# A change to a kernel

A Trainium2 kernel in raw Bass. Each change is traced through the code before it is run; then its result is given, and at the end why.

## The inputs

From the reference program:

~~~python
kernel_name = 'mk_flamingo_gated_d1_seqx_r4_5b3756'
~~~

The reference program's inputs, by name, type and shape:

~~~text
x: float32 [8, 256, 1024]
ctx_4096: float32 [8, 256, 1024]
g_xattn: float32 [1]
g_ffn: float32 [1]
L0_ffn_gate_w: float32 [2752, 1024]
L0_ffn_up_w: float32 [2752, 1024]
L0_ffn_down_w: float32 [1024, 2752]
L0_ffn_gate_w_scale: float32 []
L0_ffn_up_w_scale: float32 []
L0_ffn_down_w_scale: float32 []
L0_ffn_gate_in_scale: float32 []
L0_ffn_up_in_scale: float32 []
L0_ffn_down_in_scale: float32 []
~~~

## The kernel

This version passes the check below.

~~~python
from contextlib import ExitStack
import concourse.bass as bass
from concourse import mybir
P = 128
BATCH, SEQ, DIM, INNER = 8, 256, 1024, 2752
TT = SEQ // P
KD = DIM // P
HALVES = DIM // 512
PAIRS = -(-INNER // 256)
KI = 2 * PAIRS
TAIL = INNER - (PAIRS - 1) * 256
DTAIL = INNER - (KI - 1) * P
FULL = PAIRS - 1
EPS = 1e-5
FP8_MAX = 448.0
MIN_NORMAL = 2.0 ** -6
ROUND = 2.0 ** 20
SCORE_SCALE = float(SEQ) ** -0.5
WARM = (56, 20, 150)
def gated_xattn_ffn(nc, x, ctx, ctx_t, scalars, gate_main, gate_tail, up_main, up_tail,
                    down_main, down_tail, out):
    f32, bf16, u16 = mybir.dt.float32, mybir.dt.bfloat16, mybir.dt.uint16
    ALU, ACT, AX = mybir.AluOpType, mybir.ActivationFunctionType, mybir.AxisListType
    es = ExitStack()
    with es:
        def sb(name, shape, dt):
            return es.enter_context(nc.sbuf_tensor(name, shape, dt))
        def ps(name):
            return es.enter_context(nc.psum_tensor(name, [P, 512], f32))
        def sem(name):
            return es.enter_context(nc.semaphore(name))
        w_gate = sb("w_gate", [P, PAIRS, KD, 256], bf16)
        w_up = sb("w_up", [P, PAIRS, KD, 256], bf16)
        w_down = sb("w_down", [P, KI, DIM], bf16)
        hq = sb("hq", [P, KI, SEQ], bf16)
        qT = sb("qT", [P, 2, KD, SEQ], bf16)
        xs = [sb(f"x_row{i}", [P, TT, DIM], f32) for i in range(2)]
        ctx_sb = sb("ctx_sb", [P, TT, DIM], f32)
        ctxT = sb("ctxT", [P, KD, SEQ], f32)
        lnT = sb("lnT", [P, KD, SEQ], f32)
        z = lnT[:, :, :].rearrange("p (s a) n -> p s (a n)", s=2)
        qrow = sb("qrow", [P, 2, DIM], bf16)
        stage = qrow[:, :, :].rearrange("p a n -> p (a n)").bitcast(f32).rearrange("p (s n) -> p s n", s=2)
        probs = stage[:, 1, :].rearrange("p (t c) -> p t c", t=TT)
        zmag = sb("zmag", [P, 2, DIM], bf16)
        act_sb = sb("act_sb", [P, 2, 512], f32)
        hmag = sb("hmag", [P, 2, 512], bf16)
        ident = sb("ident", [P, P], f32)
        ident_b = sb("ident_b", [P, P], bf16)
        sc = sb("sc", [P, 8], f32)
        fac = sb("fac", [P, 8], f32)
        stats = sb("stats", [P, TT, HALVES, 6], f32)
        mv = sb("mv", [P, TT, 2], f32)
        veps = sb("veps", [P, TT], f32)
        rstd = sb("rstd", [P, TT], f32)
        nhalf = sb("nhalf", [P, TT], f32)
        nm = sb("nm", [P, TT], f32)
        rs2 = sb("rs2", [P, TT, 2], f32)
        nm2 = sb("nm2", [P, TT, 2], f32)
        rs2r = sb("rs2r", [P, TT, 2], f32)
        nm2r = sb("nm2r", [P, TT, 2], f32)
        mx = sb("mx", [P, TT], f32)
        nmx = sb("nmx", [P, TT], f32)
        den = sb("den", [P, TT], f32)
        rden = sb("rden", [P, TT], f32)
        ps_gate = [ps("ps_gate0"), ps("ps_gate1")]
        ps_up = [ps("ps_up0"), ps("ps_up1")]
        ps_down = [ps("ps_down0"), ps("ps_down1")]
        ps_misc = [ps("ps_misc0"), ps("ps_misc1")]
        s_scal = sem("scalars_loaded")
        s_x = [[sem(f"x_loaded{i}_{t}") for t in range(TT)] for i in range(2)]
        s_ctx = sem("ctx_loaded")
        s_ctxt = sem("ctxT_loaded")
        s_wgu = [sem(f"gate_up_weights{p}") for p in range(PAIRS)]
        s_wd = [sem(f"down_weights{h}") for h in range(2)]
        s_store = [sem(f"out_stored{t}") for t in range(TT)]
        s_pad = sem("padding_zeroed")
        s_ident = sem("identity_zeroed")
        s_const = sem("constants_ready")
        s_tanh = sem("tanh_ready")
        s_fac = sem("factors_ready")
        s_var = sem("variance_ready")
        s_rstd = sem("rstd_ready")
        s_nm1 = sem("norm1_ready")
        s_staged = sem("ln_staged")
        s_lnx = sem("ln_transposed")
        s_lne = sem("lnT_written")
        s_score = sem("scores_done")
        s_max = sem("max_ready")
        s_exp = sem("exp_done")
        s_prob = sem("probs_ready")
        s_att = sem("attended")
        s_x1 = sem("x1_ready")
        s_nm2 = sem("norm2_ready")
        s_zmag = sem("scaled_z_ready")
        s_z = sem("z_ready")
        s_q = sem("q_ready")
        s_qx = sem("q_transposed")
        s_qe = sem("qT_written")
        s_gate = sem("gate_done")
        s_up = sem("up_done")
        s_silu = sem("silu_done")
        s_h = sem("hidden_made")
        s_hq = sem("hidden_quantised")
        s_down = sem("down_done")
        s_out = sem("out_ready")
        s_dve = sem("dve_chain")
        NG = TT * HALVES
        NJ = 2 * TT
        def first(b):
            return isinstance(b, int) and b == 0
        block = es.enter_context(nc.Block())
        @block.sync
        def _(sp):
            sp.dma_start(sc[:, :], scalars.to_broadcast([P, 8])).then_inc(s_scal, 16)
            def load_x(a, t, odd):
                sp.dma_start(xs[odd][:, t, :], x[bass.ds(a, 1), t * P:(t + 1) * P, :].rearrange("o p n -> p (o n)"))\
                    .then_inc(s_x[odd][t], 16)
            def load_ctxt(a):
                sp.dma_start(ctxT[:, :, :], ctx_t[bass.ds(a, 1), :, :, :].rearrange("o p k n -> p (o k) n"))\
                    .then_inc(s_ctxt, 16)
            def load_ctx(a):
                sp.dma_start(ctx_sb[:, :, :], ctx[bass.ds(a, 1), :, :].rearrange("o (t p) n -> p (o t) n", p=P))\
                    .then_inc(s_ctx, 16)
            def store(b, t, odd):
                sp.wait_ge(s_out, NG * b + HALVES * (t + 1))
                sp.dma_start(out[bass.ds(b, 1), t * P:(t + 1) * P, :].rearrange("o p n -> p (o n)"), xs[odd][:, t, :])\
                    .then_inc(s_store[t], 16)
            def row(b, odd, following):
                if following:
                    sp.wait_ge(s_score, TT * b + 2 * TT)
                    load_ctxt(b + 2)
                    sp.wait_ge(s_att, NG * b + 2 * NG)
                    load_ctx(b + 2)
                for t in range(TT):
                    store(b, t, odd)
                    if following:
                        sp.wait_ge(s_store[t], 16 * b + 16)
                        load_x(b + 2, t, odd)
            for t in range(TT):
                load_x(0, t, 0)
            load_ctxt(0)
            load_ctx(0)
            for t in range(TT):
                load_x(1, t, 1)
            sp.wait_ge(s_score, TT)
            load_ctxt(1)
            sp.wait_ge(s_att, NG)
            load_ctx(1)
            with sp.Fori(0, BATCH - 3, 2) as b:
                row(b, 0, True)
                row(b + 1, 1, True)
            row(BATCH - 2, 0, False)
            row(BATCH - 1, 1, False)
            for t in range(TT):
                sp.wait_ge(s_store[t], 16 * BATCH)
        @block.gpsimd
        def _(pool):
            pool.memset(w_down[DTAIL:P, KI - 1, :], 0.0).then_inc(s_pad, 1)
            pool.wait_ge(s_pad, 1)
            pool.memset(nhalf[:, :], -0.5).then_inc(s_const, 1)
            pool.memset(ident[:, :], 0.0).then_inc(s_ident, 1)
            pool.memset(ident_b[:, :], 0.0).then_inc(s_ident, 1)
            pool.wait_ge(s_const, 1)
            pool.wait_ge(s_ident, 2)
            for m in (ident, ident_b):
                pool.affine_select(out=m[:, :], in_=m[:, :], compare_op=ALU.not_equal, fill=1.0,
                                   base=0, pattern=[[-1, P]], channel_multiplier=1).then_inc(s_const, 1)
            def inverse_root(n, t):
                pool.wait_ge(s_var, n + 1)
                pool.tensor_tensor(rstd[:, t:t + 1], veps[:, t:t + 1], nhalf[:, t:t + 1], ALU.pow)\
                    .then_inc(s_rstd, 1)
            def load_pair(p):
                pool.dma_start(w_gate[:, p, :, :], gate_main[:, p, :, :]).then_inc(s_wgu[p], 16)
                pool.dma_start(w_up[:, p, :, :], up_main[:, p, :, :]).then_inc(s_wgu[p], 16)
            load_pair(0)
            load_pair(1)
            for t in range(TT):
                inverse_root(t, t)
            for p in range(2, FULL):
                load_pair(p)
            pool.dma_start(w_gate[:, FULL, :, 0:TAIL], gate_tail).then_inc(s_wgu[FULL], 16)
            pool.dma_start(w_up[:, FULL, :, 0:TAIL], up_tail).then_inc(s_wgu[FULL], 16)
            for t in range(TT):
                inverse_root(TT + t, t)
            half = KI // 2
            pool.dma_start(w_down[:, 0:half, :], down_main[:, 0:half, :]).then_inc(s_wd[0], 16)
            pool.dma_start(w_down[:, half:KI - 1, :], down_main[:, half:KI - 1, :]).then_inc(s_wd[1], 16)
            pool.dma_start(w_down[0:DTAIL, KI - 1, :], down_tail).then_inc(s_wd[1], 16)
            with pool.Fori(1, BATCH) as a:
                for n in range(2 * TT):
                    inverse_root(2 * TT * a + n, n % TT)
        @block.scalar
        def _(act):
            act.wait_ge(s_scal, 16)
            act.activation(fac[:, 0:2], sc[:, 0:2], ACT.Tanh).then_inc(s_tanh, 1)
            def ln_stage(a, i, odd):
                t, h = divmod(i, HALVES)
                if h == 0:
                    act.wait_ge(s_nm1, TT * a + t + 1)
                if i >= 2:
                    act.wait_ge(s_lnx, NG * a + i - 1)
                act.activation(stage[:, i % 2, :], xs[odd][:, t, h * 512:(h + 1) * 512], ACT.Identity,
                               bias=nm[:, t:t + 1], scale=rstd[:, t:t + 1]).then_inc(s_staged, 1)
            def ln_evac(a, i):
                t, h = divmod(i, HALVES)
                act.wait_ge(s_lnx, NG * a + i + 1)
                act.activation(lnT[:, 4 * h:4 * h + 4, t * P:(t + 1) * P],
                               ps_misc[i % 2][:, :].rearrange("p (k n) -> p k n", n=P), ACT.Copy)\
                    .then_inc(s_lne, 1)
            def exps(a):
                for t in range(TT):
                    act.wait_ge(s_max, TT * a + t + 1)
                    act.activation(probs[:, t, :], ps_misc[t][:, 0:SEQ], ACT.Exp, bias=nmx[:, t:t + 1],
                                   scale=SCORE_SCALE, accum_out=den[:, t:t + 1]).then_inc(s_exp, 1)
            def make_z(a, j, odd):
                w, t = divmod(j, TT)
                if w == 0:
                    act.wait_ge(s_nm2, TT * a + t + 1)
                if j >= 2:
                    act.wait_ge(s_q, NJ * a + j - 1)
                act.activation(zmag[:, j % 2, :], xs[odd][:, t, :], ACT.Identity,
                               bias=nm2r[:, t, w:w + 1], scale=rs2r[:, t, w:w + 1]).then_inc(s_zmag, 1)
                act.activation(z[:, j % 2, :], xs[odd][:, t, :], ACT.Identity,
                               bias=nm2[:, t, w:w + 1], scale=rs2[:, t, w:w + 1]).then_inc(s_z, 1)
            def q_evac(a, j):
                w, t = divmod(j, TT)
                act.wait_ge(s_qx, NJ * a + j + 1)
                act.activation(qT[:, w, :, t * P:(t + 1) * P],
                               ps_misc[(j + 1) % 2][:, :].bitcast(bf16).rearrange("p (k n) -> p k n", n=P), ACT.Copy)\
                    .then_inc(s_qe, 1)
            def silu(b, p):
                act.wait_ge(s_gate, PAIRS * b + p + 1)
                if p >= 2 or not first(b):
                    act.wait_ge(s_hq, PAIRS * b + p - 1)
                if p < FULL:
                    act.activation(act_sb[:, p % 2, :], ps_gate[p % 2][:, :], ACT.Silu,
                                   scale=fac[:, 2:3]).then_inc(s_silu, 1)
                else:
                    act.activation(act_sb[:, p % 2, 0:SEQ], ps_gate[p % 2][:, 0:SEQ], ACT.Silu, scale=fac[:, 2:3])
                    act.activation(act_sb[0:DTAIL, p % 2, SEQ:2 * SEQ], ps_gate[p % 2][0:DTAIL, SEQ:2 * SEQ],
                                   ACT.Silu, scale=fac[0:DTAIL, 2:3]).then_inc(s_silu, 1)
            for i in range(NG):
                ln_stage(0, i, 0)
            exps(0)
            make_z(0, 0, 0)
            make_z(0, 1, 0)
            make_z(0, 2, 0)
            q_evac(0, 0)
            q_evac(0, 1)
            make_z(0, 3, 0)
            act.wait_ge(s_fac, 1)
            def row(b, odd, following):
                a = b + 1
                for p in range(PAIRS):
                    if following:
                        if p == 1:
                            ln_stage(a, 0, 1 - odd)
                            ln_stage(a, 1, 1 - odd)
                        if p == 2:
                            ln_evac(a, 0)
                            ln_evac(a, 1)
                        if p == 3:
                            ln_stage(a, 2, 1 - odd)
                            ln_stage(a, 3, 1 - odd)
                        if p == 4:
                            ln_evac(a, 2)
                            ln_evac(a, 3)
                        if p == 5:
                            exps(a)
                        if p == 8:
                            make_z(a, 0, 1 - odd)
                        if p == 9:
                            make_z(a, 1, 1 - odd)
                    silu(b, p)
                    if p == 0 and first(b):
                        q_evac(b, 2)
                        q_evac(b, 3)
                if following:
                    make_z(a, 2, 1 - odd)
                    make_z(a, 3, 1 - odd)
                    q_evac(a, 0)
                    q_evac(a, 1)
                    q_evac(a, 2)
                    q_evac(a, 3)
            row(0, 0, True)
            with act.Fori(1, BATCH - 2, 2) as b:
                row(b, 1, True)
                row(b + 1, 0, True)
            row(BATCH - 1, 1, False)
        @block.tensor
        def _(pe):
            pe.wait_ge(s_const, 3)
            def ln_transposes(a, i):
                pe.wait_ge(s_staged, NG * a + i + 1)
                if i >= 2:
                    pe.wait_ge(s_lne, NG * a + i - 1)
                elif not first(a):
                    pe.wait_ge(s_qe, NJ * a)
                for k in range(4):
                    m = pe.transpose(ps_misc[i % 2][:, k * P:(k + 1) * P], stage[:, i % 2, k * P:(k + 1) * P],
                                     ident[:, :])
                m.then_inc(s_lnx, 1)
            def scores(a):
                pe.wait_ge(s_lne, NG * a + NG)
                pe.wait_ge(s_ctxt, 16 * a + 16)
                for t in range(TT):
                    for k in range(KD):
                        m = pe.matmul(ps_misc[t][:, 0:SEQ], lnT[:, k, t * P:(t + 1) * P],
                                      ctxT[:, k, :], start=(k == 0), stop=(k == KD - 1))
                    m.then_inc(s_score, 1)
            def keep_warm(n):
                for _ in range(n):
                    pe.matmul(ps_down[0][:, 0:P], ident_b[:, :], ident_b[:, :], start=True, stop=True)
            def attend(a, g):
                c, h = divmod(g, HALVES)
                if g == 0:
                    pe.wait_ge(s_prob, a + 1)
                    pe.wait_ge(s_ctx, 16 * a + 16)
                if g >= 2:
                    pe.wait_ge(s_x1, NG * a + g - 1)
                for t in range(TT):
                    m = pe.matmul(ps_misc[(g + 1) % 2][:, :], probs[:, t, c * P:(c + 1) * P],
                                  ctx_sb[:, t, h * 512:(h + 1) * 512], start=(t == 0), stop=(t == TT - 1))
                m.then_inc(s_att, 1)
            def q_transposes(a, j):
                pe.wait_ge(s_q, NJ * a + j + 1)
                if j >= 2:
                    pe.wait_ge(s_qe, NJ * a + j - 1)
                else:
                    pe.wait_ge(s_x1, NG * a + NG - 1 + j)
                for k in range(KD):
                    m = pe.transpose(ps_misc[(j + 1) % 2][:, :].bitcast(bf16)[:, k * P:(k + 1) * P],
                                     qrow[:, j % 2, k * P:(k + 1) * P], ident_b[:, :])
                m.then_inc(s_qx, 1)
            def product(b, p, w):
                if p == 0:
                    pe.wait_ge(s_qe, NJ * b + TT * (w + 1))
                if w == 0:
                    pe.wait_ge(s_wgu[p], 32)
                    if p >= 2 or not first(b):
                        pe.wait_ge(s_h, PAIRS * b + p - 1)
                wt, bank, done = ((w_gate, ps_gate, s_gate), (w_up, ps_up, s_up))[w]
                for i in range(2 if p < FULL else 1):
                    for k in range(KD):
                        m = pe.matmul(bank[p % 2][:, i * SEQ:(i + 1) * SEQ], wt[:, p, k, i * P:(i + 1) * P],
                                      qT[:, w, k, :], start=(k == 0), stop=(k == KD - 1))
                if p == FULL and w == 0:
                    for k in range(KD):
                        m = pe.matmul(ps_gate[p % 2][0:DTAIL, SEQ:2 * SEQ], w_gate[:, p, k, P:TAIL], qT[:, 0, k, :],
                                      start=(k == 0), stop=(k == KD - 1))
                        pe.matmul(ps_up[p % 2][DTAIL:2 * DTAIL, SEQ:2 * SEQ], w_up[:, p, k, P:TAIL], qT[:, 1, k, :],
                                  start=(k == 0), stop=(k == KD - 1))
                m.then_inc(done, 1)
            def down(b, g, k0, k1):
                t, h = divmod(g, HALVES)
                if k0 == 0 and (g >= 2 or not first(b)):
                    pe.wait_ge(s_out, NG * b + g - 1)
                for k in range(k0, k1):
                    if g == 0 and k % 2 == 0:
                        pe.wait_ge(s_hq, PAIRS * b + k // 2 + 1)
                    if g == 0 and k == 0:
                        pe.wait_ge(s_wd[0], 16)
                    if g == 0 and k == KI // 2:
                        pe.wait_ge(s_wd[1], 32)
                    m = pe.matmul(ps_down[g % 2][:, :], hq[:, k, t * P:(t + 1) * P],
                                  w_down[:, k, h * 512:(h + 1) * 512], start=(k == 0), stop=(k == KI - 1))
                if k1 == KI:
                    m.then_inc(s_down, 1)
            keep_warm(WARM[0])
            for i in range(NG):
                ln_transposes(0, i)
            scores(0)
            keep_warm(WARM[1])
            for g in range(NG):
                attend(0, g)
            keep_warm(WARM[2])
            q_transposes(0, 0)
            q_transposes(0, 1)
            pe.wait_ge(s_pad, 1)
            def row(b, following):
                a = b + 1
                for p in range(PAIRS):
                    if p != 1 or not first(b):
                        product(b, p, 0)
                    if p == 0 and first(b):
                        product(b, 1, 0)
                        q_transposes(b, 2)
                        q_transposes(b, 3)
                    if following:
                        if p == 1:
                            ln_transposes(a, 0)
                            ln_transposes(a, 1)
                        if p == 4:
                            scores(a)
                        if p == 6:
                            attend(a, 2)
                            attend(a, 3)
                    product(b, p, 1)
                    if following:
                        if p == 3:
                            ln_transposes(a, 2)
                            ln_transposes(a, 3)
                        if p == 5:
                            attend(a, 0)
                            attend(a, 1)
                down(b, 0, 0, KI - 4)
                down(b, 1, 0, KI // 2)
                down(b, 0, KI - 4, KI)
                down(b, 1, KI // 2, KI)
                if following:
                    q_transposes(a, 0)
                    q_transposes(a, 1)
                down(b, 2, 0, KI)
                if following:
                    q_transposes(a, 2)
                down(b, 3, 0, KI)
                if following:
                    q_transposes(a, 3)
            row(0, True)
            with pe.Fori(1, BATCH - 1) as b:
                row(b, True)
            row(BATCH - 1, False)
        @block.vector
        def _(dve):
            marks = [0]
            def mark(ins):
                marks[0] += 1
                ins.then_inc(s_dve, 1)
                return marks[0]
            def need(n):
                dve.wait_ge(s_dve, n)
            def fence():
                need(marks[0])
                dve.sem_clear(s_dve)
                marks[0] = 0
            dve.wait_ge(s_scal, 16)
            need(mark(dve.reciprocal(fac[:, 5:8], sc[:, 5:8])))
            dve.scalar_tensor_tensor(out=fac[:, 2:3], in0=sc[:, 2:3], scalar=-1.0, in1=sc[:, 5:6],
                                     op0=ALU.mult, op1=ALU.mult)
            need(mark(dve.scalar_tensor_tensor(out=fac[:, 3:4], in0=sc[:, 3:4], scalar=sc[:, 6:7], in1=fac[:, 7:8],
                                               op0=ALU.mult, op1=ALU.mult)))
            need(mark(dve.tensor_scalar(fac[:, 3:4], fac[:, 3:4], -1.0, None, ALU.mult)))
            dve.wait_ge(s_tanh, 1)
            dve.scalar_tensor_tensor(out=fac[:, 4:5], in0=sc[:, 4:5], scalar=sc[:, 7:8], in1=fac[:, 1:2],
                                     op0=ALU.mult, op1=ALU.mult).then_inc(s_fac, 1)
            dve.wait_ge(s_fac, 1)
            def tile_stats(t, h, odd):
                return mark(dve.bn_stats(stats[:, t, h, :], xs[odd][:, t, h * 512:(h + 1) * 512]))
            def aggregate(t):
                return mark(dve.bn_aggr(mv[:, t, :], stats[:, t, :, :].rearrange("p h s -> p (h s)")))
            def variance(t):
                dve.tensor_scalar(veps[:, t:t + 1], mv[:, t:t + 1, 1], EPS, None, ALU.add).then_inc(s_var, 1)
            def ln1_stats(a, t, odd):
                dve.wait_ge(s_x[odd][t], 8 * a + 16 - 8 * odd)
                for h in range(HALVES):
                    n = tile_stats(t, h, odd)
                need(n)
                need(aggregate(t))
                variance(t)
            def norm1(a, t):
                dve.wait_ge(s_rstd, 2 * TT * a + t + 1)
                dve.scalar_tensor_tensor(out=nm[:, t:t + 1], in0=mv[:, t:t + 1, 0], scalar=-1.0,
                                         in1=rstd[:, t:t + 1], op0=ALU.mult, op1=ALU.mult).then_inc(s_nm1, 1)
            def norm2(a, t):
                dve.wait_ge(s_rstd, 2 * TT * a + TT + t + 1)
                n = mark(dve.tensor_scalar(rs2[:, t, :], fac[:, 5:7], rstd[:, t:t + 1], None, ALU.mult))
                need(n)
                n = mark(dve.tensor_scalar(nm2[:, t, :], rs2[:, t, :], mv[:, t:t + 1, 0], -1.0, ALU.mult, ALU.mult))
                dve.tensor_scalar(rs2r[:, t, :], rs2[:, t, :], ROUND, None, ALU.mult)
                need(n)
                dve.tensor_scalar(nm2r[:, t, :], nm2[:, t, :], ROUND, None, ALU.mult).then_inc(s_nm2, 1)
            def maxima(a, t):
                dve.wait_ge(s_score, TT * a + t + 1)
                need(mark(dve.reduce_max(mx[:, t:t + 1], ps_misc[t][:, 0:SEQ], AX.X)))
                dve.tensor_scalar(nmx[:, t:t + 1], mx[:, t:t + 1], -SCORE_SCALE, None, ALU.mult).then_inc(s_max, 1)
            def normalise(a, t):
                dve.wait_ge(s_exp, TT * a + t + 1)
                need(mark(dve.reciprocal(rden[:, t:t + 1], den[:, t:t + 1])))
                last = dve.tensor_scalar(probs[:, t, :], probs[:, t, :], rden[:, t:t + 1], None, ALU.mult)
                if t == TT - 1:
                    last.then_inc(s_prob, 1)
            def residual1(a, g, odd):
                c, h = divmod(g, HALVES)
                dve.wait_ge(s_att, NG * a + g + 1)
                at = xs[odd][:, c, h * 512:(h + 1) * 512]
                return dve.scalar_tensor_tensor(out=at, in0=ps_misc[(g + 1) % 2][:, :], scalar=fac[:, 0:1], in1=at,
                                                op0=ALU.mult, op1=ALU.add).then_inc(s_x1, 1)
            def attended(a, t, odd):
                for h in range(HALVES):
                    residual1(a, t * HALVES + h, odd)
                dve.wait_ge(s_x1, NG * a + HALVES * (t + 1))
                for h in range(HALVES):
                    n = tile_stats(t, h, odd)
                need(n)
                need(aggregate(t))
                variance(t)
            at = {}
            def hidden_product(b, p):
                dve.wait_ge(s_silu, PAIRS * b + p + 1)
                dve.wait_ge(s_up, PAIRS * b + p + 1)
                if p < FULL:
                    v = act_sb[:, p % 2, :]
                    dve.scalar_tensor_tensor(out=v, in0=ps_up[p % 2][:, :], scalar=fac[:, 3:4], in1=v,
                                             op0=ALU.mult, op1=ALU.mult).then_inc(s_h, 1)
                else:
                    v = act_sb[:, p % 2, 0:SEQ]
                    dve.scalar_tensor_tensor(out=v, in0=ps_up[p % 2][:, 0:SEQ], scalar=fac[:, 3:4], in1=v,
                                             op0=ALU.mult, op1=ALU.mult)
                    v = act_sb[0:DTAIL, p % 2, SEQ:2 * SEQ]
                    dve.scalar_tensor_tensor(out=v, in0=ps_up[p % 2][DTAIL:2 * DTAIL, SEQ:2 * SEQ],
                                             scalar=fac[0:DTAIL, 3:4], in1=v, op0=ALU.mult, op1=ALU.mult)\
                        .then_inc(s_h, 1)
            def hidden_exponent(b, p):
                dve.wait_ge(s_h, PAIRS * b + p + 1)
                high = act_sb[:, p % 2, :].bitcast(u16).rearrange("p (n two) -> p n two", two=2)[:, :, 1]
                at["exponent"] = mark(dve.tensor_scalar(hmag[:, p % 2, :].bitcast(u16), high, 0x7F80, 0x0040,
                                                        ALU.bitwise_and, ALU.bitwise_or))
            def hidden_range(p):
                need(at["exponent"])
                m = hmag[:, p % 2, :]
                at["magnitude"] = mark(dve.tensor_scalar(m, m, 1.5 * MIN_NORMAL, 1.5 * 2.0 ** 8, ALU.max, ALU.min))
            def hidden_add(p):
                need(at["magnitude"])
                v = act_sb[:, p % 2, :]
                at["sum"] = mark(dve.scalar_tensor_tensor(out=v, in0=hmag[:, p % 2, :], scalar=ROUND, in1=v,
                                                          op0=ALU.mult, op1=ALU.add))
            def hq_pair(p):
                return hq[:, 2 * p:2 * p + 2, :].rearrange("p a n -> p (a n)")
            def hidden_subtract(b, p):
                if p == 0 and not first(b):
                    dve.wait_ge(s_down, NG * b)
                need(at["sum"])
                at["rounded"] = mark(dve.scalar_tensor_tensor(out=hq_pair(p), in0=hmag[:, p % 2, :], scalar=-ROUND,
                                                              in1=act_sb[:, p % 2, :], op0=ALU.mult, op1=ALU.add))
            def hidden_clip(p):
                need(at["rounded"])
                dve.tensor_scalar(hq_pair(p), hq_pair(p), FP8_MAX, -FP8_MAX, ALU.min, ALU.max).then_inc(s_hq, 1)
            row_at = {}
            def row_exponent(a, j):
                dve.wait_ge(s_zmag, NJ * a + j + 1)
                m = zmag[:, j % 2, :].bitcast(u16)
                row_at["exponent", j] = mark(dve.tensor_scalar(m, m, 0x7F80, 0x0040, ALU.bitwise_and, ALU.bitwise_or))
            def row_add(a, j):
                dve.wait_ge(s_z, NJ * a + j + 1)
                need(row_at["exponent", j])
                v = z[:, j % 2, :]
                row_at["sum", j] = mark(dve.scalar_tensor_tensor(
                    out=v, in0=zmag[:, j % 2, :], scalar=1.5 * MIN_NORMAL * ROUND, in1=v, op0=ALU.max, op1=ALU.add))
            def row_subtract(a, j):
                if j >= 2:
                    dve.wait_ge(s_qx, NJ * a + j - 1)
                need(row_at["sum", j])
                row_at["rounded", j] = mark(dve.scalar_tensor_tensor(
                    out=qrow[:, j % 2, :], in0=zmag[:, j % 2, :], scalar=1.5 * MIN_NORMAL * ROUND, in1=z[:, j % 2, :],
                    op0=ALU.max, op1=ALU.subtract))
            def row_clip(j):
                need(row_at["rounded", j])
                dve.tensor_scalar(qrow[:, j % 2, :], qrow[:, j % 2, :], FP8_MAX, -FP8_MAX, ALU.min, ALU.max)\
                    .then_inc(s_q, 1)
            def residual2(b, g, odd):
                t, h = divmod(g, HALVES)
                dve.wait_ge(s_down, NG * b + g + 1)
                at = xs[odd][:, t, h * 512:(h + 1) * 512]
                dve.scalar_tensor_tensor(out=at, in0=ps_down[g % 2][:, :], scalar=fac[:, 4:5], in1=at,
                                         op0=ALU.mult, op1=ALU.add).then_inc(s_out, 1)
            for t in range(TT):
                ln1_stats(0, t, 0)
            for t in range(TT):
                norm1(0, t)
            for i in range(NG):
                t, h = divmod(i, HALVES)
                dve.wait_ge(s_lnx, i + 1)
                dve.tensor_copy(lnT[:, 4 * h:4 * h + 4, t * P:(t + 1) * P],
                                ps_misc[i % 2][:, :].rearrange("p (k n) -> p k n", n=P)).then_inc(s_lne, 1)
            for t in range(TT):
                maxima(0, t)
            for t in range(TT):
                normalise(0, t)
            attended(0, 0, 0)
            norm2(0, 0)
            attended(0, 1, 0)
            norm2(0, 1)
            row_exponent(0, 0)
            row_add(0, 0)
            row_exponent(0, 1)
            row_subtract(0, 0)
            row_add(0, 1)
            row_clip(0)
            row_subtract(0, 1)
            row_exponent(0, 2)
            row_clip(1)
            row_add(0, 2)
            row_exponent(0, 3)
            row_subtract(0, 2)
            row_add(0, 3)
            row_clip(2)
            row_subtract(0, 3)
            row_clip(3)
            def row(b, odd, following):
                fence()
                a = b + 1
                for p in range(PAIRS):
                    if following:
                        if p == 0:
                            ln1_stats(a, 0, 1 - odd)
                            norm1(a, 0)
                        if p == 4:
                            for t in range(TT):
                                maxima(a, t)
                        if p == 6:
                            for t in range(TT):
                                attended(a, t, 1 - odd)
                    hidden_product(b, p)
                    if following and p == 2:
                        norm1(a, 1)
                    if p >= 1:
                        hidden_subtract(b, p - 1)
                    hidden_exponent(b, p)
                    if p >= 1:
                        hidden_clip(p - 1)
                    hidden_range(p)
                    if following:
                        if p == 1:
                            ln1_stats(a, 1, 1 - odd)
                        if p == 6:
                            for t in range(TT):
                                norm2(a, t)
                        if p == 4:
                            for t in range(TT):
                                normalise(a, t)
                        if p == 8:
                            row_exponent(a, 0)
                        if p == 9:
                            row_add(a, 0)
                        if p == 10:
                            row_exponent(a, 1)
                    hidden_add(p)
                    if following and p == 9:
                        row_subtract(a, 0)
                if following:
                    row_clip(0)
                hidden_subtract(b, PAIRS - 1)
                hidden_clip(PAIRS - 1)
                if following:
                    row_add(a, 1)
                    row_subtract(a, 1)
                    row_clip(1)
                residual2(b, 0, odd)
                if following:
                    row_exponent(a, 2)
                    row_add(a, 2)
                    row_exponent(a, 3)
                    row_subtract(a, 2)
                residual2(b, 1, odd)
                if following:
                    row_add(a, 3)
                    row_clip(2)
                    row_subtract(a, 3)
                    row_clip(3)
                residual2(b, 2, odd)
                residual2(b, 3, odd)
            row(0, 0, True)
            with dve.Fori(1, BATCH - 2, 2) as b:
                row(b, 1, True)
                row(b + 1, 0, True)
            row(BATCH - 1, 1, False)
def kernel(x, ctx_4096, g_xattn, g_ffn, L0_ffn_gate_w, L0_ffn_up_w, L0_ffn_down_w, L0_ffn_gate_w_scale,
           L0_ffn_up_w_scale, L0_ffn_down_w_scale, L0_ffn_gate_in_scale, L0_ffn_up_in_scale, L0_ffn_down_in_scale):
    import numpy as np
    import concourse.bacc as bacc
    from concourse.bass_utils import run_bass_kernel_spmd
    def up_pairs(w):
        w = np.asarray(w)
        main = w[:FULL * 256].reshape(FULL, 256, KD, P).transpose(3, 0, 2, 1)
        tail = w[FULL * 256:].reshape(TAIL, KD, P).transpose(2, 1, 0)
        return np.ascontiguousarray(main), np.ascontiguousarray(tail)
    gate_main, gate_tail = up_pairs(L0_ffn_gate_w)
    up_main, up_tail = up_pairs(L0_ffn_up_w)
    down = np.asarray(L0_ffn_down_w)
    down_main = np.ascontiguousarray(down[:, :(KI - 1) * P].reshape(DIM, KI - 1, P).transpose(2, 1, 0))
    down_tail = np.ascontiguousarray(down[:, (KI - 1) * P:].transpose(1, 0))
    ctx = np.ascontiguousarray(np.asarray(ctx_4096))
    ctx_t = np.ascontiguousarray(ctx.reshape(BATCH, SEQ, KD, P).transpose(0, 3, 2, 1))
    scalars = np.concatenate([np.asarray(s).reshape(1, 1) for s in (
        g_xattn, g_ffn, L0_ffn_gate_w_scale, L0_ffn_up_w_scale, L0_ffn_down_w_scale,
        L0_ffn_gate_in_scale, L0_ffn_up_in_scale, L0_ffn_down_in_scale)], axis=1)
    nc = bacc.Bacc("TRN2", target_bir_lowering=False, num_devices=1)
    arrays, args = {}, []
    for name, a in (("x", np.ascontiguousarray(np.asarray(x))), ("ctx", ctx), ("ctx_t", ctx_t), ("scalars", scalars),
                    ("gate_main", gate_main), ("gate_tail", gate_tail), ("up_main", up_main),
                    ("up_tail", up_tail), ("down_main", down_main), ("down_tail", down_tail)):
        arrays[name] = a
        args.append(nc.dram_tensor(name, a.shape, mybir.dt.from_np(a.dtype), kind="ExternalInput").ap())
    args.append(nc.dram_tensor("out", (BATCH, SEQ, DIM), mybir.dt.float32, kind="ExternalOutput").ap())
    gated_xattn_ffn(nc, *args)
    r = run_bass_kernel_spmd(nc, [arrays], core_ids=[0])
    return r.results[0]["out"]
~~~

## The check

Each version is built for the chip and then run in the instruction-level simulator with its race detector on. The run must end, and the outputs must be finite and agree with the reference within bounds. A version can fail by a data race, a semaphore race, a deadlock, NaN or inf, wrong values, a read of memory that it has not written, or a refusal by the build. The simulator fills memory that was never written with NaN and refuses most reads of bytes that still belong to an earlier tile. The race detector takes semaphore waits and drains, with what follows from them, as order. Queue order serves between TensorE's matmuls and transposes, except in the row-tile case below; on another engine it does not order a compute instruction's write after an earlier compute instruction's read, whatever the distance. It also counts as data races, when nothing orders them, two engines on one PSUM bank and 32-partition quadrant, reads included; two matmuls from different row tiles of one tiling mode into one bank and quadrant; and two Pool instructions in which different Q7 cores both read or both write the same 16 partitions, the cores being counted from each operand's start partition. A wait on an engine's compute instruction covers its earlier compute instructions. Most reads of SBUF or PSUM bytes last written under another tensor's name are refused, padding included.

## Change 1, to the kernel above

~~~diff
--- before.py
+++ after.py
@@ -17,7 +17,7 @@
 ROUND = 2.0 ** 20
 SCORE_SCALE = float(SEQ) ** -0.5
 WARM = (56, 20, 150)
-def gated_xattn_ffn(nc, x, ctx, ctx_t, scalars, gate_main, gate_tail, up_main, up_tail,
+def gated_xattn_ffn(nc, x, x_t, ctx, ctx_t, scalars, gate_main, gate_tail, up_main, up_tail,
                     down_main, down_tail, out):
     f32, bf16, u16 = mybir.dt.float32, mybir.dt.bfloat16, mybir.dt.uint16
     ALU, ACT, AX = mybir.AluOpType, mybir.ActivationFunctionType, mybir.AxisListType
@@ -37,11 +37,10 @@
         xs = [sb(f"x_row{i}", [P, TT, DIM], f32) for i in range(2)]
         ctx_sb = sb("ctx_sb", [P, TT, DIM], f32)
         ctxT = sb("ctxT", [P, KD, SEQ], f32)
-        lnT = sb("lnT", [P, KD, SEQ], f32)
-        z = lnT[:, :, :].rearrange("p (s a) n -> p s (a n)", s=2)
+        xT = sb("xT", [P, KD, SEQ], f32)
+        z = xT[:, :, :].rearrange("p (s a) n -> p s (a n)", s=2)
         qrow = sb("qrow", [P, 2, DIM], bf16)
-        stage = qrow[:, :, :].rearrange("p a n -> p (a n)").bitcast(f32).rearrange("p (s n) -> p s n", s=2)
-        probs = stage[:, 1, :].rearrange("p (t c) -> p t c", t=TT)
+        probs = qrow[:, 1, :].bitcast(f32).rearrange("p (t c) -> p t c", t=TT)
         zmag = sb("zmag", [P, 2, DIM], bf16)
         act_sb = sb("act_sb", [P, 2, 512], f32)
         hmag = sb("hmag", [P, 2, 512], bf16)
@@ -54,7 +53,8 @@
         veps = sb("veps", [P, TT], f32)
         rstd = sb("rstd", [P, TT], f32)
         nhalf = sb("nhalf", [P, TT], f32)
-        nm = sb("nm", [P, TT], f32)
+        means = sb("means", [P, TT, P], f32)
+        srstd = sb("srstd", [P, TT], f32)
         rs2 = sb("rs2", [P, TT, 2], f32)
         nm2 = sb("nm2", [P, TT, 2], f32)
         rs2r = sb("rs2r", [P, TT, 2], f32)
@@ -69,6 +69,7 @@
         ps_misc = [ps("ps_misc0"), ps("ps_misc1")]
         s_scal = sem("scalars_loaded")
         s_x = [[sem(f"x_loaded{i}_{t}") for t in range(TT)] for i in range(2)]
+        s_xt = sem("xT_loaded")
         s_ctx = sem("ctx_loaded")
         s_ctxt = sem("ctxT_loaded")
         s_wgu = [sem(f"gate_up_weights{p}") for p in range(PAIRS)]
@@ -81,10 +82,9 @@
         s_fac = sem("factors_ready")
         s_var = sem("variance_ready")
         s_rstd = sem("rstd_ready")
-        s_nm1 = sem("norm1_ready")
-        s_staged = sem("ln_staged")
-        s_lnx = sem("ln_transposed")
-        s_lne = sem("lnT_written")
+        s_copied = sem("means_copied")
+        s_mean = sem("means_transposed")
+        s_centred = sem("xT_centred")
         s_score = sem("scores_done")
         s_max = sem("max_ready")
         s_exp = sem("exp_done")
@@ -116,6 +116,9 @@
             def load_x(a, t, odd):
                 sp.dma_start(xs[odd][:, t, :], x[bass.ds(a, 1), t * P:(t + 1) * P, :].rearrange("o p n -> p (o n)"))\
                     .then_inc(s_x[odd][t], 16)
+            def load_xt(a):
+                sp.dma_start(xT[:, :, :], x_t[bass.ds(a, 1), :, :, :].rearrange("o p k n -> p (o k) n"))\
+                    .then_inc(s_xt, 16)
             def load_ctxt(a):
                 sp.dma_start(ctxT[:, :, :], ctx_t[bass.ds(a, 1), :, :, :].rearrange("o p k n -> p (o k) n"))\
                     .then_inc(s_ctxt, 16)
@@ -134,11 +137,15 @@
                     load_ctx(b + 2)
                 for t in range(TT):
                     store(b, t, odd)
+                    if following and t == 0:
+                        sp.wait_ge(s_q, NJ * b + 2 * NJ)
+                        load_xt(b + 2)
                     if following:
                         sp.wait_ge(s_store[t], 16 * b + 16)
                         load_x(b + 2, t, odd)
             for t in range(TT):
                 load_x(0, t, 0)
+            load_xt(0)
             load_ctxt(0)
             load_ctx(0)
             for t in range(TT):
@@ -147,6 +154,8 @@
             load_ctxt(1)
             sp.wait_ge(s_att, NG)
             load_ctx(1)
+            sp.wait_ge(s_q, NJ)
+            load_xt(1)
             with sp.Fori(0, BATCH - 3, 2) as b:
                 row(b, 0, True)
                 row(b + 1, 1, True)
@@ -194,25 +203,11 @@
         def _(act):
             act.wait_ge(s_scal, 16)
             act.activation(fac[:, 0:2], sc[:, 0:2], ACT.Tanh).then_inc(s_tanh, 1)
-            def ln_stage(a, i, odd):
-                t, h = divmod(i, HALVES)
-                if h == 0:
-                    act.wait_ge(s_nm1, TT * a + t + 1)
-                if i >= 2:
-                    act.wait_ge(s_lnx, NG * a + i - 1)
-                act.activation(stage[:, i % 2, :], xs[odd][:, t, h * 512:(h + 1) * 512], ACT.Identity,
-                               bias=nm[:, t:t + 1], scale=rstd[:, t:t + 1]).then_inc(s_staged, 1)
-            def ln_evac(a, i):
-                t, h = divmod(i, HALVES)
-                act.wait_ge(s_lnx, NG * a + i + 1)
-                act.activation(lnT[:, 4 * h:4 * h + 4, t * P:(t + 1) * P],
-                               ps_misc[i % 2][:, :].rearrange("p (k n) -> p k n", n=P), ACT.Copy)\
-                    .then_inc(s_lne, 1)
             def exps(a):
                 for t in range(TT):
                     act.wait_ge(s_max, TT * a + t + 1)
                     act.activation(probs[:, t, :], ps_misc[t][:, 0:SEQ], ACT.Exp, bias=nmx[:, t:t + 1],
-                                   scale=SCORE_SCALE, accum_out=den[:, t:t + 1]).then_inc(s_exp, 1)
+                                   scale=srstd[:, t:t + 1], accum_out=den[:, t:t + 1]).then_inc(s_exp, 1)
             def make_z(a, j, odd):
                 w, t = divmod(j, TT)
                 if w == 0:
@@ -240,8 +235,6 @@
                     act.activation(act_sb[:, p % 2, 0:SEQ], ps_gate[p % 2][:, 0:SEQ], ACT.Silu, scale=fac[:, 2:3])
                     act.activation(act_sb[0:DTAIL, p % 2, SEQ:2 * SEQ], ps_gate[p % 2][0:DTAIL, SEQ:2 * SEQ],
                                    ACT.Silu, scale=fac[0:DTAIL, 2:3]).then_inc(s_silu, 1)
-            for i in range(NG):
-                ln_stage(0, i, 0)
             exps(0)
             make_z(0, 0, 0)
             make_z(0, 1, 0)
@@ -254,18 +247,6 @@
                 a = b + 1
                 for p in range(PAIRS):
                     if following:
-                        if p == 1:
-                            ln_stage(a, 0, 1 - odd)
-                            ln_stage(a, 1, 1 - odd)
-                        if p == 2:
-                            ln_evac(a, 0)
-                            ln_evac(a, 1)
-                        if p == 3:
-                            ln_stage(a, 2, 1 - odd)
-                            ln_stage(a, 3, 1 - odd)
-                        if p == 4:
-                            ln_evac(a, 2)
-                            ln_evac(a, 3)
                         if p == 5:
                             exps(a)
                         if p == 8:
@@ -291,22 +272,20 @@
         @block.tensor
         def _(pe):
             pe.wait_ge(s_const, 3)
-            def ln_transposes(a, i):
-                pe.wait_ge(s_staged, NG * a + i + 1)
-                if i >= 2:
-                    pe.wait_ge(s_lne, NG * a + i - 1)
-                elif not first(a):
+            def transpose_means(a):
+                pe.wait_ge(s_copied, TT * a + TT)
+                if not first(a):
                     pe.wait_ge(s_qe, NJ * a)
-                for k in range(4):
-                    m = pe.transpose(ps_misc[i % 2][:, k * P:(k + 1) * P], stage[:, i % 2, k * P:(k + 1) * P],
-                                     ident[:, :])
-                m.then_inc(s_lnx, 1)
+                for t in range(TT):
+                    m = pe.matmul(ps_misc[1][:, t * P:(t + 1) * P], means[:, t, :], ident[:, :], start=True, stop=True)
+                m.then_inc(s_mean, 1)
             def scores(a):
-                pe.wait_ge(s_lne, NG * a + NG)
                 pe.wait_ge(s_ctxt, 16 * a + 16)
                 for t in range(TT):
                     for k in range(KD):
-                        m = pe.matmul(ps_misc[t][:, 0:SEQ], lnT[:, k, t * P:(t + 1) * P],
+                        if k % 4 == 0:
+                            pe.wait_ge(s_centred, NG * a + HALVES * t + k // 4 + 1)
+                        m = pe.matmul(ps_misc[t][:, 0:SEQ], xT[:, k, t * P:(t + 1) * P],
                                       ctxT[:, k, :], start=(k == 0), stop=(k == KD - 1))
                     m.then_inc(s_score, 1)
             def keep_warm(n):
@@ -368,8 +347,7 @@
                 if k1 == KI:
                     m.then_inc(s_down, 1)
             keep_warm(WARM[0])
-            for i in range(NG):
-                ln_transposes(0, i)
+            transpose_means(0)
             scores(0)
             keep_warm(WARM[1])
             for g in range(NG):
@@ -388,9 +366,8 @@
                         q_transposes(b, 2)
                         q_transposes(b, 3)
                     if following:
-                        if p == 1:
-                            ln_transposes(a, 0)
-                            ln_transposes(a, 1)
+                        if p == 2:
+                            transpose_means(a)
                         if p == 4:
                             scores(a)
                         if p == 6:
@@ -398,9 +375,6 @@
                             attend(a, 3)
                     product(b, p, 1)
                     if following:
-                        if p == 3:
-                            ln_transposes(a, 2)
-                            ln_transposes(a, 3)
                         if p == 5:
                             attend(a, 0)
                             attend(a, 1)
@@ -434,6 +408,7 @@
                 need(marks[0])
                 dve.sem_clear(s_dve)
                 marks[0] = 0
+            dve.wait_ge(s_const, 3)
             dve.wait_ge(s_scal, 16)
             need(mark(dve.reciprocal(fac[:, 5:8], sc[:, 5:8])))
             dve.scalar_tensor_tensor(out=fac[:, 2:3], in0=sc[:, 2:3], scalar=-1.0, in1=sc[:, 5:6],
@@ -458,10 +433,19 @@
                 need(n)
                 need(aggregate(t))
                 variance(t)
-            def norm1(a, t):
-                dve.wait_ge(s_rstd, 2 * TT * a + t + 1)
-                dve.scalar_tensor_tensor(out=nm[:, t:t + 1], in0=mv[:, t:t + 1, 0], scalar=-1.0,
-                                         in1=rstd[:, t:t + 1], op0=ALU.mult, op1=ALU.mult).then_inc(s_nm1, 1)
+                dve.tensor_scalar(means[:, t, :], ident[:, :], 0.0, mv[:, t:t + 1, 0], ALU.mult, ALU.add)\
+                    .then_inc(s_copied, 1)
+            def norm1(a):
+                dve.wait_ge(s_rstd, 2 * TT * a + TT)
+                return mark(dve.tensor_scalar(srstd[:, :], rstd[:, :], SCORE_SCALE, None, ALU.mult))
+            def centre(a, t):
+                if t == 0:
+                    dve.wait_ge(s_mean, a + 1)
+                    dve.wait_ge(s_xt, 16 * a + 16)
+                for h in range(2):
+                    at = xT[:, 4 * h:4 * h + 4, t * P:(t + 1) * P]
+                    mean = ps_misc[1][:, t * P:(t + 1) * P].rearrange("p (o n) -> p o n", o=1).to_broadcast([P, 4, P])
+                    dve.tensor_tensor(at, at, mean, ALU.subtract).then_inc(s_centred, 1)
             def norm2(a, t):
                 dve.wait_ge(s_rstd, 2 * TT * a + TT + t + 1)
                 n = mark(dve.tensor_scalar(rs2[:, t, :], fac[:, 5:7], rstd[:, t:t + 1], None, ALU.mult))
@@ -473,7 +457,8 @@
             def maxima(a, t):
                 dve.wait_ge(s_score, TT * a + t + 1)
                 need(mark(dve.reduce_max(mx[:, t:t + 1], ps_misc[t][:, 0:SEQ], AX.X)))
-                dve.tensor_scalar(nmx[:, t:t + 1], mx[:, t:t + 1], -SCORE_SCALE, None, ALU.mult).then_inc(s_max, 1)
+                dve.scalar_tensor_tensor(out=nmx[:, t:t + 1], in0=mx[:, t:t + 1], scalar=-1.0, in1=srstd[:, t:t + 1],
+                                         op0=ALU.mult, op1=ALU.mult).then_inc(s_max, 1)
             def normalise(a, t):
                 dve.wait_ge(s_exp, TT * a + t + 1)
                 need(mark(dve.reciprocal(rden[:, t:t + 1], den[:, t:t + 1])))
@@ -566,13 +551,9 @@
                                          op0=ALU.mult, op1=ALU.add).then_inc(s_out, 1)
             for t in range(TT):
                 ln1_stats(0, t, 0)
-            for t in range(TT):
-                norm1(0, t)
-            for i in range(NG):
-                t, h = divmod(i, HALVES)
-                dve.wait_ge(s_lnx, i + 1)
-                dve.tensor_copy(lnT[:, 4 * h:4 * h + 4, t * P:(t + 1) * P],
-                                ps_misc[i % 2][:, :].rearrange("p (k n) -> p k n", n=P)).then_inc(s_lne, 1)
+            norm1(0)
+            centre(0, 0)
+            centre(0, 1)
             for t in range(TT):
                 maxima(0, t)
             for t in range(TT):
@@ -604,7 +585,6 @@
                     if following:
                         if p == 0:
                             ln1_stats(a, 0, 1 - odd)
-                            norm1(a, 0)
                         if p == 4:
                             for t in range(TT):
                                 maxima(a, t)
@@ -613,7 +593,7 @@
                                 attended(a, t, 1 - odd)
                     hidden_product(b, p)
                     if following and p == 2:
-                        norm1(a, 1)
+                        norm1(a)
                     if p >= 1:
                         hidden_subtract(b, p - 1)
                     hidden_exponent(b, p)
@@ -623,6 +603,8 @@
                     if following:
                         if p == 1:
                             ln1_stats(a, 1, 1 - odd)
+                        if p in (2, 3):
+                            centre(a, p - 2)
                         if p == 6:
                             for t in range(TT):
                                 norm2(a, t)
@@ -645,10 +627,10 @@
                 if following:
                     row_add(a, 1)
                     row_subtract(a, 1)
+                    row_exponent(a, 2)
                     row_clip(1)
                 residual2(b, 0, odd)
                 if following:
-                    row_exponent(a, 2)
                     row_add(a, 2)
                     row_exponent(a, 3)
                     row_subtract(a, 2)
@@ -680,6 +662,8 @@
     down = np.asarray(L0_ffn_down_w)
     down_main = np.ascontiguousarray(down[:, :(KI - 1) * P].reshape(DIM, KI - 1, P).transpose(2, 1, 0))
     down_tail = np.ascontiguousarray(down[:, (KI - 1) * P:].transpose(1, 0))
+    x = np.ascontiguousarray(np.asarray(x))
+    x_t = np.ascontiguousarray(x.reshape(BATCH, SEQ, KD, P).transpose(0, 3, 2, 1))
     ctx = np.ascontiguousarray(np.asarray(ctx_4096))
     ctx_t = np.ascontiguousarray(ctx.reshape(BATCH, SEQ, KD, P).transpose(0, 3, 2, 1))
     scalars = np.concatenate([np.asarray(s).reshape(1, 1) for s in (
@@ -687,7 +671,7 @@
         L0_ffn_gate_in_scale, L0_ffn_up_in_scale, L0_ffn_down_in_scale)], axis=1)
     nc = bacc.Bacc("TRN2", target_bir_lowering=False, num_devices=1)
     arrays, args = {}, []
-    for name, a in (("x", np.ascontiguousarray(np.asarray(x))), ("ctx", ctx), ("ctx_t", ctx_t), ("scalars", scalars),
+    for name, a in (("x", x), ("x_t", x_t), ("ctx", ctx), ("ctx_t", ctx_t), ("scalars", scalars),
                     ("gate_main", gate_main), ("gate_tail", gate_tail), ("up_main", up_main),
                     ("up_tail", up_tail), ("down_main", down_main), ("down_tail", down_tail)):
         arrays[name] = a
~~~

### Trace

**1. The hunks, in order.**
- Signature, host code and `arrays`: a new input `x_t` of [8, 128, 8, 256].
- `lnT` becomes `xT`, 8192 bytes, still aliased by `z`. `stage` goes, and `probs` is now the f32 view of `qrow[:, 1, :]`.
- `nm` goes. `means` (1024 bytes) and `srstd` (8 bytes) arrive.
- Semaphores `s_nm1`, `s_staged`, `s_lnx`, `s_lne` are replaced by `s_xt`, `s_copied`, `s_mean`, `s_centred`.
- SP gains `load_xt`, with waits on `s_q`.
- ACT loses `ln_stage` and `ln_evac`; the Exp scale becomes `srstd`.
- PE gains `transpose_means` into `ps_misc[1]` at p == 2, and `scores` waits on `s_centred` for each half.
- DVE gains a wait on `s_const`, the `means` write, a new `norm1`, and `centre` at p == 2 and p == 3. `nmx` uses `srstd`, and `row_exponent(a, 2)` moves up.

**2. Space.** Three weight tensors at 45056 give 135168. `hq` 11264, `qT` 8192, `xs` 16384, and `ctx_sb`, `ctxT`, `xT` 24576 bring it to 195584. `qrow`, `zmag`, `act_sb` at 4096 each, `hmag` 2048, the identities 768 and `means` 1024 bring it to 211712. The small tensors add 304 bytes, or 576 with 32-byte padding, giving at most 212288. The limit is about 208 KiB, so it fits.

**3. Arithmetic.** `means[k, t, m]` is the mean of row k for every m. The product with `ident` gives out[m, n] = mean of row n, on every partition. `xT` holds sequence index n on its free axis, so `at - mean` is the centred x. The scores then lack only rstd, one value per output partition, and `srstd` supplies it in both Exp and `nmx`. `rstd` is positive, so the maximum stays the maximum. The values agree.

**4. Operands.** `centre` has one SBUF input, one PSUM input and an SBUF output of [128, 4, 128], all f32. The Trainium skill's PSUM page allows one PSUM tensor input to VectorE. The broadcast has step 0 on a free dimension. Both matmuls of `transpose_means` use `start=True` in one bank, but neither accumulates afterwards, and clearing the bits leaves the data.

**5. `means`, `mv`, `ident`.** DVE reads `ident` after `dve.wait_ge(s_const, 3)`, so both selects are finished. Is `means` overwritten while PE reads it? The next write is in row b's p == 0. The preceding `centre` waited for `s_mean >= a + 1`, which PE raises after its reads. The copy reads `mv` after `need(aggregate(t))`; `attended` rewrites `mv` after that same `s_mean` wait, and PE reached it through `s_copied`.

**6. `srstd`, `rstd`, `veps`.** `norm1(a)` waits for 4a + 2, so both first inversions are in. Its mark is not needed at once, but `maxima` executes a `need` on a later mark before reading `srstd`, and a wait covers earlier instructions. Rewriting `srstd` follows `normalise`, which waited for `s_exp`. Pool rewrites `rstd` only after `s_var` from `attended`, behind those waits.

**7. `xT` and its loads.** `load_xt(1)` waits for `s_q >= 4`, by which time `row_clip(3)` has followed the last read of `z`. In the loop, `NJ * b + 2 * NJ` at b = 0 is 8, row 1's last clip. At b = 5 it is 28, row 6's last clip, and the load is for row 7. The clips do not depend on that load, so no cycle forms. ACT writes `z` after `s_nm2`, downstream of attention and so of the `scores` reads.

**8. `probs` and the moved exponent.** `exps(a)` follows four `q_evac` calls that waited for PE's reads of `qrow`. `row_exponent(a, 2)` waits for `make_z(a, 2)`, which needs `s_q >= 4a + 1`. That is `row_clip(0)`, already issued before `row_clip(1)`. It closes.

**9. Bank 1 before the means.** `transpose_means(1)` waits for `s_qe >= 4`, all evacuations of row 0's q, including ACT's two after `silu(0, 0)`. PE issued the matching transposes at p == 0. The earlier readers of both `ps_misc` banks are finished.

**10. Bank 1 between `centre` and `scores`.** The writer is `transpose_means`, which puts mean t at columns 128t to 128t + 127. The reader is `centre(a, t)`, twice for each t. For a = 0 the increments are: (t=0, h=0) makes 1, (0, 1) makes 2, (1, 0) makes 3, (1, 1) makes 4. Both operations for t = 1 read `ps_misc[1][:, 128:256]`.

`scores(0)` with t = 0 waits for 1 at k = 0 and 2 at k = 4, and writes `ps_misc[0]`. With t = 1, k = 0, the wait is `NG * a + HALVES * t + k // 4 + 1` = 0 + 2 + 0 + 1 = 3. The matmul then writes `ps_misc[t][:, 0:SEQ]`, columns 0 to 255 of `ps_misc[1]`. Does anything make it follow the fourth subtraction, which still reads columns 128 to 255? The wait for 4 comes only at k = 4, four matmuls later. `s_ctxt` comes from SP, and its load does not follow `centre`. Nothing orders this pair.

**11. The same pair in later rows.** For a = 1, `scores` runs at PE's p == 4, after `product(b, 4, 0)`, whose wait `s_h >= PAIRS * b + 3` covers `hidden_product(b, 2)`. `centre(a, 1)` stands in DVE's p == 3, later. `product(b, 3, 1)` adds no wait on DVE. The t = 1, k = 0 wait is 4 + 3 = 7, and the last read raises 8. The pair is unordered here too, and for a = 7 with 31 against 32.

**12. Does timing hide it?** Eight f32 matmuls for t = 0 stand before the write, and the subtraction is only 512 elements per partition. The values will therefore probably be right. The check, however, takes order from semaphores and not from elapsed time. The pair is a TensorE write against a VectorE read on the same bytes, bank and all four quadrants.

**13. Weighing.** The arithmetic, the loads, the space and the aliases hold. The half-by-half wait protects the `xT` halves, yet it lets the first t = 1 matmul overwrite the transposed means before the second half's subtraction is known to have read them. The gap is structural and present from row 0. The forecast is a data race on `ps_misc[1]`, reported in the first `scores`.

Verdict before the run: it fails with a data race (chance of passing: 5 in 100).

### Result

The version failed with a data race.

~~~text
PsumBankConflict: PSUM bank conflict (core 0): PE WRITE(ps_misc1) and the earlier DVE READ(ps_misc1) both use PSUM bank 7, partitions 0-31, and nothing orders them: the earlier instruction is DVE instruction #20 and engine PE is only synchronized with DVE instructions through #19.
Prior Instruction I-2585 : DVE TensorTensor out=[dt.float32@xT_set+1152:[[2048, 128], [256, 4], [1, 128]]] in=[dt.float32@xT_set+1152:[[2048, 128], [256, 4], [1, 128]], dt.float32@ps_misc1_set+128:[[512, 128], [0, 4], [1, 128]]] op=AluOpType.subtract  update:S[xT_centred]++1
Current Instruction I-658 :  PE Matmult wait:S[xT_centred]>=3 out=[dt.float32@ps_misc1_set:[[512, 128], [1, 256]]] in=[dt.float32@ctxT_set:[[2048, 128], [1, 256]], dt.float32@xT_set+128:[[2048, 128], [1, 128]]] start_tensor_calc=True stop_tensor_calc=False tile_size=(128, 128) tile_position=(0, 0) 
~~~

## Trying a fix

Steps 10 and 11 found it: I-658 is the t = 1, k = 0 matmul, whose `xT_centred` wait of 3 covers DVE only through #19; I-2585 is #20, the fourth subtraction, which reads `ps_misc1` from column 128. The first t = 1 wait must count it too.

~~~diff
--- before.py
+++ after.py
@@ -285,5 +285,5 @@
                     for k in range(KD):
                         if k % 4 == 0:
-                            pe.wait_ge(s_centred, NG * a + HALVES * t + k // 4 + 1)
+                            pe.wait_ge(s_centred, NG * a + HALVES * t + max(t, k // 4) + 1)
                         m = pe.matmul(ps_misc[t][:, 0:SEQ], xT[:, k, t * P:(t + 1) * P],
                                       ctxT[:, k, :], start=(k == 0), stop=(k == KD - 1))
~~~

The waits become 1 and 2 for t = 0, and 4 and 4 for t = 1, so bank 1 is overwritten only after every subtraction has read it; the same formula mends the later rows. `centre(a, 1)` needs only PE work issued before `scores(a)`, so the higher count closes no cycle. Space is unchanged. A later fault, hidden by this early stop, is the remaining risk, but the traced orders in later rows hold. Chance of passing: 90 in 100.

The patched version passed the check.

The pass confirms that the new waits order the bank's reads and writes in the simulator; the patched version was not run on a chip. The patch cures the fault. It gives up the half-by-half start for t = 1, which makes the second t = 1 wait redundant, and keeps it for t = 0. The one expression serves all rows, and the code shows no other place to mend.

## Why change 1 failed

The deciding rule is in the check's description and in the Trainium skill's PSUM page: two engines on one bank and quadrant need an order. Before the change, `scores` waited for `s_lne` at `NG * a + NG` ahead of its first matmul, so every evacuation had finished reading. On a chip an overlap raises `PSUM_COLLISION` and spoils reads; a collision is plausible there (not run).

The trace in hindsight. Step 10 decided it, and the message confirms both the pair and the bank. The sums 211712 and 212288, the waits 28, 7 against 8 and 31 against 32, and the `s_h` argument recount correctly. Step 12 rests partly on a guess: "will therefore probably be right". Of its "Eight f32 matmuls", only the four with k = 4 to 7 are sure to follow the second increment, and the wait for 3 is met just as the fourth subtraction falls due, so the margin is unproven. The later rows in step 11 have the same gap by the code, though the message shows row 0 only. The patched version, which differs only in these waits, settles space, operands and the `xT` loads as far as the check goes.

To carry over. When waits are split so that matmuls may start on part of an operand, check the matmul's output bank as well: every earlier access of another engine to the same quadrants of that bank, here the subtractions that read the transposed means, must be ordered before the first write, by a wait or by what follows from one.
